# A change to a kernel

A Trainium2 kernel in raw Bass. Each change is traced through the code before it is run; then its result is given, and at the end why.

## The inputs

From the reference program:

~~~python
kernel_name = 'mk_perceiver_d2_seqx_r8_117eb7'
~~~

The reference program's inputs, by name, type and shape:

~~~text
x: float32 [2, 128, 128]
ctx_1024: float32 [2, 2048, 128]
mask_BxS2_ik0: int32 [2, 2048]
L0_xattn_Wq: float32 [128, 128]
L0_xattn_bq: float32 [128]
L0_xattn_Wk: float32 [128, 128]
L0_xattn_bk: float32 [128]
L0_xattn_Wv: float32 [128, 128]
L0_xattn_bv: float32 [128]
L0_xattn_Wo: float32 [128, 128]
L0_xattn_bo: float32 [128]
L0_attn_Wq: float32 [128, 128]
L0_attn_Wk: float32 [128, 128]
L0_attn_Wv: float32 [128, 128]
L0_attn_Wo: float32 [128, 128]
L0_ffn_Wr: float32 [128, 8]
L0_ffn_br: float32 [8]
L0_ffn_W1: float32 [8, 128, 512]
L0_ffn_b1: float32 [8, 512]
L0_ffn_W2: float32 [8, 512, 128]
L0_ffn_b2: float32 [8, 128]
L1_xattn_Wq: float32 [128, 128]
L1_xattn_Wkv: float32 [128, 256]
L1_xattn_Wproj: float32 [128, 128]
L1_xattn_bproj: float32 [128]
L1_attn_W_in: float32 [128, 512]
L1_attn_b_in: float32 [512]
L1_attn_conv_w: float32 [256, 1, 4]
L1_attn_conv_b: float32 [256]
L1_attn_W_bc: float32 [256, 512]
L1_attn_b_bc: float32 [512]
L1_attn_log_decay: float32 [256]
L1_attn_W_out: float32 [256, 128]
L1_attn_b_out: float32 [128]
L1_ffn_w_gate: float32 [512, 128]
L1_ffn_w_up: float32 [512, 128]
L1_ffn_w_down: float32 [128, 512]
~~~

## The kernel

This version passes the check below. Parts that the changes do not touch are left out, as marked.

~~~python
import concourse.bass as bass
from concourse import mybir
from contextlib import ExitStack
import numpy as np
ALU = mybir.AluOpType
ACT = mybir.ActivationFunctionType
AX = mybir.AxisListType
F32 = mybir.dt.float32
BF16 = mybir.dt.bfloat16
I32 = mybir.dt.int32
U32 = mybir.dt.uint32
P = 128
B = 2
H, DH = 16, 8
G = 4
J = H // G
CTX = 2048
NT = CTX // P
NS = 2
E, SLOTS, CAP = 8, 32, 20
HC = 4
# ... lines 22 to 28 stand in the diff
LAST = (1, 2, 3, 0)
def columns(**widths):
    at, out = 0, {}
    for name, w in widths.items():
        out[name] = (at, at + w)
        at += w
    return out, at
FIRST, FIRST_W = columns(wq=P, wk=P, wv=P, bq=1, bk=1, ctx=B * P)
CONST, CONST_W = columns(ident=P, causal=P, causalT=P, before=P, cos=P, sin=P, scaled=J, row=J, row16=J * G, slot=SLOTS, tile=1,
                         batch=B, expert=E)
CONSTB, CONSTB_W = columns(ident=P, causal=P, causalT=P, before=P)
SELF, SELF_W = columns(wq=P, wqs=P, wk=P, wks=P, wv=P, wo=P)
ROWS, ROWS_W = columns(bv=P, bo=P, br=E, bproj=P, bout=P, cb=P)
MOE, MOE_W = columns(wr=E, b1=E * HC, b2=2 * P)
CROSS, CROSS_W = columns(wq=P, wk=P, wv=P, wo=P)
SCAN, SCAN_W = columns(win=4 * P, bin=4, cw=8, cb=2, bbc=4, ld=2, wout=2 * P, wbc=8 * P)
FFN, FFN_W = columns(gate=4 * P, up=4 * P, down=4 * P)
def program(nc, d):
    with ExitStack() as ctx:
# ... lines 48 to 52 left out
        def sem(name):
            if name not in made:
                made[name] = ctx.enter_context(nc.semaphore(name))
            return made[name]
        EACH = dict(qd=(0, 2, 3), kt=(0, 1, 3), kb=(0, 0, 0), mj=(0, 0, 0), os=(0, 0, 0), z=(0, 0, 0), att=(0, 0, 0), attT=(0, 0, 0),
                    at=(0, 0, 0), mq=(0, 2, 4), qb=(0, 0, 0), qs=(0, 4, 8), ks=(0, 4, 8),
                    ex=(0, 4, 8))
        def upto(p, name, n, unit=0):
            return n if unit >= B else EACH.get(name, (0, 2, 4))["ABD".index(p[0])] + n
        X = sb("X", [P, B, P])
# ... lines 63 to 82 left out
        headed = part(const, CONST, "scaled")
# ... lines 84 to 95 left out
        QT = sb("QT", [P, B, P])
        KT = sb("KT", [P, B * NS, P])
        QB = sb("QB", [P, B, J, P])
# ... lines 99 to 204 left out
        sh = sb("sh", [P, B])
        banks = ps("banks", [P, 8, 512])
        S = banks[:, 0:4, :]
        T = banks[:, 4:6, :]
        O = banks[:, 6, :]
        D = banks[:, 7, :]
        def bank(half, g):
            return banks[:, 4 * half + g, :]
# ... lines 213 to 255 left out
        def _(e):
# ... lines 257 to 275 left out
            def spread_queries(p, batches):
                for b in batches:
                    e.wait_ge(sem("qt"), upto(p, "qt", b + 1))
                    e.tensor_tensor(QB[:, b, :, :], QT[:, b, :].unsqueeze(1).to_broadcast([P, J, P]),
                                    headed.unsqueeze(2).to_broadcast([P, J, P]), ALU.mult).then_inc(sem("qb"), 1)
            power(0)
            e.wait_ge(sem("qd"), upto("A_", "qd", B))
# ... lines 283 to 290 left out
            spread_queries("D_", range(B))
# ... lines 292 to 298 left out
            for m in range(3):
# ... lines 300 to 304 left out
                e.tensor_scalar(wtmp[:, :], wtmp[:, :], MAGIC, 1.0, ALU.subtract, ALU.min).then_inc(sem("w_round"), 1)
# ... lines 306 to 316 left out
        def _(e):
            e.dma_start(const[:, :], d["const"]).then_inc(sem("const_in"), 16)
            e.wait_ge(sem("const_in"), 16)
            e.activation(constb[:, :], const[:, 0:CONSTB_W], ACT.Copy).then_inc(sem("constb"), 1)
            def exps(p, u, half, order, bias=0.0):
                for k, g in enumerate(order):
                    e.wait_ge(sem(f"ks{u}"), upto(p, "ks", k + 1, u))
                    e.activation(PX[:, u, g, :], bank(half, g), ACT.Exp, bias=bias).then_inc(sem(f"ex{u}"), 1)
            def heads_out(p, b, source):
                e.wait_ge(sem("pv"), upto(p, "pv", b + 1))
                e.activation(OS[:, b, :], source, ACT.Copy).then_inc(sem("os"), 1)
            def heads_turned(p, b, source):
                e.wait_ge(sem("attT"), upto(p, "attT", b + 1))
                e.activation(AT[:, b, :], source, ACT.Copy).then_inc(sem("at"), 1)
# ... lines 331 to 333 left out
            def values_out(v, b, source):
                out = v[:, b, :].rearrange("p (g x) -> p g x", g=G)[:, :, 0:32 * J].rearrange("p g (j x) -> p g j x", j=J)
                e.activation(out[:, :, :, 0:DH], source.rearrange("p (g j d) -> p g j d", g=G, j=J), ACT.Copy)\
                    .then_inc(sem("va"), 1)
            def xn_transposed(n, b):
                e.wait_ge(sem("xn_t"), B * n + b + 1)
                e.activation(tile(xnT, b), T[:, b, 0:P], ACT.Copy).then_inc(sem("xnT"), 1)
            def queries_of_A(b):
                xn_transposed(0, b)
                e.wait_ge(sem("A_q"), b + 1)
                e.activation(QT[:, b, :], T[:, b, P:2 * P], ACT.Identity,
                             bias=part(first, FIRST, "bq")).then_inc(sem("qt"), 1)
            e.wait_ge(sem("A_k"), 1)
            e.activation(KT[:, 0:B, :].rearrange("p b k -> p (b k)"), O[:, 0:B * P], ACT.Identity,
                         bias=part(first, FIRST, "bk")).then_inc(sem("kt"), 1)
            queries_of_A(0)
            queries_of_A(1)
            e.wait_ge(sem("pool_zero"), 7)
            e.wait_ge(sem("A_v"), B)
            for b in range(B):
                values_out(VA, b, S[:, 1, b * P:(b + 1) * P])
            attention("A_")
            for b in range(B):
# ... lines 357 to 366 stand in the diff
            xn_transposed(2, 0)
            e.wait_ge(sem("D_v"), 1)
            for s in range(B * NS):
                e.activation(VX[:, s, :, 0:DH], S[:, 1, s * P:(s + 1) * P].rearrange("p (h d) -> p h d", d=DH),
                             ACT.Copy).then_inc(sem("va"), 1)
            xn_transposed(2, 1)
            e.wait_ge(sem("C_lg"), 1)
            e.activation(lg[:, :, :], lg[:, :, :], ACT.Exp).then_inc(sem("C_exp"), 1)
            e.wait_ge(sem("late_in"), 32)
            e.activation(avec[:, 0:2], part(scanw, SCAN, "ld"), ACT.Exp).then_inc(sem("decay_exp"), 1)
            for b in range(B):
                e.wait_ge(sem("C_buf"), b + 1)
                e.activation(buf[:, :, b, :], T[:, b, 0:E * SLOTS].rearrange("p (e s) -> p e s", e=E),
                             ACT.Copy).then_inc(sem("C_bufs"), 1)
            e.wait_ge(sem("C_ct"), 1)
            e.activation(combT[:, :, :, :].rearrange("p b h t -> p (b h t)"), D[:, :], ACT.Copy).then_inc(sem("C_cts"), 1)
            def weight_sums():
                e.wait_ge(sem("late_in"), 32)
                for m in range(3):
                    if m:
                        e.wait_ge(sem("wabs"), m)
                    e.activation(wjunk[:, :], ffn[:, m * HC * P:(m + 1) * HC * P], ACT.Abs,
                                 accum_out=wabs[:, m:m + 1]).then_inc(sem("wabs"), 1)
            weight_sums()
            for i in range(4):
                e.wait_ge(sem("C_hb"), i + 1)
                t = hid[:, 2 * i:2 * i + 2, :, :]
                e.activation(t, t, ACT.Relu).then_inc(sem("C_h"), 1)
            e.wait_ge(sem("D_masks"), 1)
            e.activation(biasR[:, :, :].rearrange("p t k -> p (t k)"), T[:, 0, :], ACT.Copy).then_inc(sem("D_bias"), 1)
# ... lines 397 to 403 stand in the diff
            e.wait_ge(sem("D_bias"), 2)
            exps("D_", 0, 0, range(G), biasK[:, 0:1])
            exps("D_", 1, 0, range(G), biasK[:, 1:2])
            heads_out("D_", 0, bank(0, 0))
            exps("D_", 2, 1, range(G), biasK[:, 2:3])
            exps("D_", 3, 0, LAST, biasK[:, 3:4])
            heads_turned("D_", 0, bank(1, 2)[:, 0:P])
            heads_out("D_", 1, bank(1, 0))
            heads_turned("D_", 1, bank(0, 2)[:, 0:P])
            with e.If(many > NS):
                for b in range(B):
                    n = e.value_load(cnti[0:1, b:b + 1], min_val=0, max_val=NT)
                    with e.Fori(0, NT) as i:
                        with e.If(n > i):
                            e.wait_ge(sem(f"g_shift{b}"), i + 1)
                            e.activation(gal[:, :], gal[:, :], ACT.Exp)
                            t = PR[:, 0:2, :, :].rearrange("p a j k -> p (a j k)")
                            e.activation(t, t, ACT.Exp).then_inc(sem(f"g_exp{b}"), 1)
                    e.wait_ge(sem(f"g_attT{b}"), 1)
                    e.activation(AT[:, b, :], T[:, 1, 0:P], ACT.Copy).then_inc(sem("g_at"), 1)
# ... lines 424 to 430 left out
            for ct in range(2):
                e.wait_ge(sem("E_g"), ct + 1)
                e.activation(thg[:, ct, :], S[:, 2 + ct, 0:B * P], ACT.Tanh, scale=0.5,
                             bias=bgh[:, ct:ct + 1]).then_inc(sem("E_thg"), 1)
            e.wait_ge(sem("E_convp"), 1)
            e.activation(th[:, 1, :], T[:, 0, 0:B * P], ACT.Tanh, scale=0.5).then_inc(sem("E_th"), 1)
            e.wait_ge(sem("E_conv"), 1)
            e.activation(th[:, 0, :], conv[:, :, :].rearrange("p b t -> p (b t)"), ACT.Tanh,
                         scale=0.5).then_inc(sem("E_th"), 1)
            for b in range(B):
                e.wait_ge(sem("F_gate"), 2 * b + 1)
                e.wait_ge(sem("F_ch"), 1)
                e.activation(thf[:, b, :], S[:, 2 * b, :], ACT.Tanh, scale=ch[:, b:b + 1]).then_inc(sem("F_th"), 1)
            e.wait_ge(sem("F_hqt"), 1)
            e.activation(hqT[:, 0, :, :].rearrange("p h t -> p (h t)"),
                         T[:, 0, :].bitcast(BF16)[:, 0:HC * P], ACT.Copy).then_inc(sem("F_hqs"), 1)
        @block.vector
        def _(e):
# ... lines 449 to 457 left out
            def residual(p, b):
                source = S[:, b, 0:P] if p == "C_" else bank(b, 3)[:, 0:P]
# ... lines 460 to 468 left out
            def normalise(n, b):
                e.wait_ge(sem("rstd"), B * n + b + 1)
                e.tensor_scalar(xn[:, b, :], X[:, b, :], mv[:, b, 0:1], rstd[:, b:b + 1], ALU.subtract,
                                ALU.mult).then_inc(sem("xn"), 1)
            def greatest(p, u, half, out):
                for k in range(2):
                    e.wait_ge(sem(f"qs{u}"), upto(p, "qs", 2 * k + 2, u))
# ... lines 476 to 478 left out
                    last.then_inc(sem(f"mx{u}"), 1)
            def shifts(p, b, source):
                e.wait_ge(sem("mt"), upto(p, "mt", b + 1))
                e.tensor_tensor(EX[:, b, :, :], source.unsqueeze(1).to_broadcast([P, J, P]),
                                rowed.unsqueeze(2).to_broadcast([P, J, P]), ALU.mult).then_inc(sem("sh"), 1)
            def normalised(p, b, source, scale_by=None):
                e.wait_ge(sem("z"), upto(p, "z", b + 1))
                z = source.rearrange("p (h r) -> p h r", h=H)
                link(e.reciprocal(RSUM[:, b, :], z[:, :, DH]))
                r = RSUM[:, b, :].unsqueeze(2).to_broadcast([P, H, DH])
                if scale_by is None:
                    e.tensor_tensor(att[:, b, :, :], z[:, :, 0:DH], r, ALU.mult).then_inc(sem("att"), 1)
                else:
                    e.scalar_tensor_tensor(att[:, b, :, :], z[:, :, 0:DH], scale_by[:, b:b + 1], r, ALU.mult,
                                           ALU.mult).then_inc(sem("att"), 1)
            def spread_queries(p, b):
                e.wait_ge(sem("qt"), upto(p, "qt", b + 1))
                e.tensor_tensor(QB[:, b, :, :], QT[:, b, :].unsqueeze(1).to_broadcast([P, J, P]),
                                headed.unsqueeze(2).to_broadcast([P, J, P]), ALU.mult).then_inc(sem("qd"), 1)
            def greatest_of_keys(p, b, halves):
                for k in halves:
                    e.wait_ge(sem(f"qs{b}"), upto(p, "qs", 2 * k + 2 if b == 0 else 4 - k, b))
                    e.tensor_reduce(R[:, b, 2 * k:2 * k + 2, 0:J * G],
                                    banks[:, 4 * b + 2 * k:4 * b + 2 * k + 2, :].rearrange("p g (c i) -> p g c i", i=32),
                                    AX.X, ALU.max, negate=True, apply_transpose=True).then_inc(sem(f"mx{b}"), 1)
            def shifts_of_keys(p, b, source):
                e.wait_ge(sem("mt"), upto(p, "mt", b + 1))
                e.tensor_reduce(MQ[:, b, :], source.rearrange("p (k i) -> p i k", k=G), AX.X, ALU.min)\
                    .then_inc(sem("mq"), 1)
                e.wait_ge(sem("mq"), upto(p, "mq", b + 1))
                e.tensor_tensor(EX[:, b, :, :].rearrange("p j (c i) -> p (j c) i", i=32),
                                MQ[:, b, :].unsqueeze(1).to_broadcast([P, J * G, 32]),
                                rowed16.unsqueeze(2).to_broadcast([P, J * G, 32]), ALU.mult).then_inc(sem("sh"), 1)
            def divided(p, b):
                e.wait_ge(sem("sum"), upto(p, "sum", b + 1))
                link(e.reciprocal(RC[:, b, :], bank(b, 1)[:, 0:P]))
                e.wait_ge(sem("pv"), upto(p, "pv", b + 1))
                e.tensor_tensor(AT[:, b, :], bank(b, 2)[:, 0:P], RC[:, b, :], ALU.mult).then_inc(sem("on"), 1)
# ... lines 517 to 524 stand in the diff
                    between()
                divided(p, 0)
                first_batch(p)
                normalise(n, 0)
                divided(p, 1)
                if ahead:
                    ahead(0)
                residual(p, 1)
                moments(1)
                if ahead:
                    ahead(1)
                normalise(n, 1)
            def first_batch(p):
                residual(p, 0)
                moments(0)
            def both_batches(p, n, factor=None):
                if factor is None:
                    e.wait_ge(sem("out"), upto(p, "out", B))
# ... lines 543 to 564 left out
            def spread(p, t):
                e.tensor_tensor(KB[:, t, :, :], KT[:, t, :].unsqueeze(1).to_broadcast([P, J, P]),
                                headed.unsqueeze(2).to_broadcast([P, J, P]), ALU.mult).then_inc(sem("kb"), 1)
# ... lines 568 to 573 left out
            def kept_counts():
                e.wait_ge(sem("act_t"), 1)
                e.tensor_copy(lstin[:, :, :].rearrange("p b j -> p (b j)"), D[0:1, 0:B * NT])
                e.tensor_copy(cnti[:, :], D[0:1, B * NT:B * NT + B])
                e.tensor_reduce(most[:, :], D[0:1, B * NT:B * NT + B], AX.X, ALU.max)
                e.tensor_copy(cnt[:, :], D[:, B * NT:B * NT + B]).then_inc(sem("listed"), 1)
            def tile_list():
# ... lines 581 to 588 left out
                link(e.tensor_scalar(idf[:, :, :], lst[:, :, :], 1.0, 1.0, ALU.max, ALU.subtract))
# ... lines 590 to 594 left out
            for b in range(B):
                moments(b)
            for b in range(B):
                normalise(0, b)
            kept_tiles()
            for b in range(B):
                spread_queries("A_", b)
            kept_counts()
            e.wait_ge(sem("pool_zero"), 7)
            cs = const[:, CONST["cos"][0]:CONST["sin"][1]].rearrange("p (k t) -> p k t", k=2)
            def rotate(b, k):
                source = ((S[:, 0, :], S[:, 2, :]) if b == 0 else (O, D))[k]
                out = (KT, QT)[k][:, b, :]
                e.wait_ge(sem(("B_k", "B_q")[k]), b + 1)
                link(e.tensor_tensor(rope[:, k, :, :], source[:, 0:2 * P].rearrange("p (k t) -> p k t", k=2), cs, ALU.mult))
                e.tensor_tensor(out, rope[:, k, 0, :], rope[:, k, 1, :], ALU.add).then_inc(sem(("kt", "qt")[k]), 1)
            def ahead_of_B(k):
# ... lines 612 to 620 stand in the diff
                link(e.tensor_scalar(wmean[:, :], biasK[:, 8:11], 1.0 / (HC * P * P), EPS, ALU.mult, ALU.max))
                e.reciprocal(wscale[:, :], wmean[:, :]).then_inc(sem("wscale"), 1)
            def decay_vector():
                e.wait_ge(sem("decay_exp"), 1)
                link(e.tensor_scalar(avec[:, 0:2], avec[:, 0:2], 1.0, None, ALU.add))
                e.reciprocal(avec[:, 2:4], avec[:, 0:2]).then_inc(sem("avec"), 1)
            def keys_of_D():
                for b in range(B):
                    for s in range(NS):
                        t = b * NS + s
                        e.wait_ge(sem("maskS_in"), 16 * B * NS)
                        link(e.tensor_scalar(keepS[:, t, :], maskS[:, t, :], 0.0, have[:, b, s:s + 1], ALU.not_equal,
                                             ALU.mult))
                        e.tensor_scalar(biasS[0:1, t, :], keepS[:, t, :], 1.0, -NEG, ALU.subtract, ALU.mult)\
                            .then_inc(sem("D_mask"), 1)
                e.wait_ge(sem("kt"), upto("D_", "kt", 1))
                for t in range(B * NS):
                    spread("D_", t)
            attention("B_", 2, late=late_of_B)
# ... lines 640 to 642 left out
            e.tensor_tensor(lg[:, :, :], L, lmax[:, :].unsqueeze(2).to_broadcast([P, B, E]), ALU.subtract)\
# ... lines 644 to 664 left out
            e.tensor_scalar(far[:, :, :], oh[:, :, :], 1.0, -2.0 * P, ALU.subtract, ALU.mult)
# ... lines 666 to 687 left out
            for b in range(B):
                e.wait_ge(sem("C_y"), b + 1)
                e.tensor_tensor(ysb[:, b, :, :].rearrange("p h c -> p (h c)"), (O, D)[b][:, 0:2 * P],
# ... lines 691 to 694 left out
            def general(b):
# ... lines 696 to 700 left out
                with e.Fori(0, NT) as i:
                    with e.If(n > i):
# ... lines 703 to 705 left out
                        e.tensor_scalar(gbias[0:1, :], gkeep[:, :], 1.0, -NEG, ALU.subtract, ALU.mult)
                        e.wait_ge(sem(f"g_kv{b}"), i + 1)
                        e.tensor_tensor(gKB[:, :, :], T[:, 0, 0:P].unsqueeze(1).to_broadcast([P, J, P]),
                                        headed.unsqueeze(2).to_broadcast([P, J, P]), ALU.mult)
# ... lines 710 to 717 left out
                        e.tensor_tensor(gal[:, :], gm[:, :], gmn[:, :], ALU.subtract)
                        e.drain()
                        e.tensor_copy(gm[:, :], gmn[:, :])
                        e.tensor_tensor(PR[:, 0:2, :, :].rearrange("p a j k -> p (a j) k"), sc,
                                        gmn[:, :].unsqueeze(2).to_broadcast([P, H, P]), ALU.subtract)\
# ... lines 723 to 742 left out
            def joined(b):
                e.wait_ge(sem(f"mx{NS * b}"), upto("D_", "mx", 2, NS * b))
                e.wait_ge(sem(f"mx{NS * b + 1}"), upto("D_", "mx", 2, NS * b + 1))
                e.tensor_tensor(R[:, b, :, 0:J], MX[:, b, 0, :, :], MX[:, b, 1, :, :], ALU.min).then_inc(sem("D_mj"), 1)
            for b in range(B):
# ... lines 748 to 750 left out
                shifts("D_", b, bank(b, 3)[:, 0:P])
            normalised("D_", 0, bank(1, 1), nanf)
            normalised("D_", 1, bank(0, 1), nanf)
# ... lines 754 to 761 left out
            for k in range(3):
# ... lines 763 to 766 left out
                else:
                    ins.then_inc(sem("E_conv"), 1)
# ... lines 769 to 786 left out
            def output(ct, ready):
                e.wait_ge(sem("dve_step"), ready)
                e.wait_ge(sem("E_c"), ct + 1)
                e.scalar_tensor_tensor(gated[:, ct, :], (O, D)[ct][:, 0:B * P], bbc2[:, ct:ct + 1], thg[:, ct, :], ALU.add,
# ... lines 791 to 799 left out
            def quantise(src, peak, factor, scale, tmp, out, done):
                link(e.tensor_scalar(factor, peak, EPS, 1.0 / 127.0, ALU.max, ALU.mult))
                link(e.reciprocal(scale, factor))
                rounded = [step(e.tensor_scalar(tmp[:, b, :], src[:, b, :], scale[:, b:b + 1], MAGIC, ALU.mult, ALU.add))
                           for b in range(B)]
                for b in range(B):
                    e.wait_ge(sem("dve_step"), rounded[b])
                    e.tensor_scalar(out[:, b, :], tmp[:, b, :], MAGIC, 127.0, ALU.subtract, ALU.min).then_inc(sem(done), 1)
# ... lines 808 to 831 left out
            quantise(hm, hmax[:, :], kd[:, :], sh[:, :], thf, hq, "F_hq")
# ... lines 833 to 837 left out
            for b in range(B):
                e.wait_ge(sem("F_out"), b + 1)
                e.scalar_tensor_tensor(X[:, b, :], (O, D)[b][:, 0:P], kd[:, b:b + 1], X[:, b, :], ALU.mult, ALU.add)\
                    .then_inc(sem("x_out"), 1)
        @block.tensor
        def _(e):
# ... lines 844 to 848 left out
            def keep_warm(where, spare=S[:, 3, :]):
                for _ in range(WARM[where]):
                    mm(spare.rearrange("p (j k) -> p j k", j=J), onesb[:, :],
                       onesb[:, :].unsqueeze(1).to_broadcast([P, J, P]))
            def query_scores(p, b, t, half, groups):
                for g in groups:
                    last = e.matmul(bank(half, g), quarter(QT, g)[:, b, :],
                                    quarter(KB, g)[:, t, :, :].rearrange("p j k -> p (j k)"), start=False, stop=True,
                                    tile_position=(32 * g, 0), skip_group_check=True)
                    last.then_inc(sem(f"qs{t}"), 1)
            def key_scores(b, t, half, groups, first):
                for g in groups:
                    e.matmul(bank(half, g), quarter(KT, g)[:, t, :],
                             quarter(QB, g)[:, b, :, :].rearrange("p j k -> p (j k)"), start=first, stop=False,
                             tile_position=(32 * g, 0), skip_group_check=True)
            def subtract(p, b, t, half, groups):
                for g in groups:
                    e.matmul(bank(half, g), quarter(ones, g)[:, :],
                             quarter(EX, g)[:, b, :, :].rearrange("p j k -> p (j k)"), start=False, stop=True,
                             tile_position=(32 * g, 0), skip_group_check=True).then_inc(sem(f"ks{t}"), 1)
            def causal(half, g, name):
                mm(bank(half, g).rearrange("p (j k) -> p j k", j=J), identb,
                   part(constb, CONSTB, name).unsqueeze(1).to_broadcast([P, J, P]), stop=False)
# ... lines 872 to 889 left out
            def project(p, b, wo, brow):
                out = bank(b, 3)[:, 0:P]
# ... lines 892 to 895 left out
            def greatest_turned(p, b, out):
                e.transpose(out[:, 0:P], R[:, b, :, :].rearrange("p g r -> p (g r)"), ident).then_inc(sem("mt"), 1)
            def scores(p, b, groups):
                for g in groups:
                    e.matmul(bank(b, g), quarter(KT, g)[:, b, :], quarter(QB, g)[:, b, :, :].rearrange("p j k -> p (j k)"),
                             start=False, stop=False, tile_position=(32 * g, 0), skip_group_check=True)\
                        .then_inc(sem(f"qs{b}"), 1)
            def sums(p, b, g):
                e.wait_ge(sem(f"ex{b}"), upto(p, "ex", max(g + 1, 2), b))
                for j in range(J):
                    last = e.matmul(bank(b, 1)[32 * j:32 * j + 32, 0:P], oneg[:, 32 * g:32 * g + 32],
                                    PX[:, b, g, j * P:(j + 1) * P], start=(g == 0), stop=(g == G - 1),
                                    tile_position=(0, 32 * j), skip_group_check=True)
                if g == G - 1:
                    last.then_inc(sem("sum"), 1)
            def weigh(p, b, v, g):
                e.wait_ge(sem(f"ex{b}"), upto(p, "ex", max(g + 1, 3), b))
                for j in range(J):
                    last = e.matmul(bank(b, 2)[32 * j:32 * j + 32, 0:P], v[:, b, 32 * (g * J + j):32 * (g * J + j) + 32],
                                    PX[:, b, g, j * P:(j + 1) * P], start=(g == 0), stop=(g == G - 1),
                                    tile_position=(0, 32 * j), skip_group_check=True)
                if g == G - 1:
                    last.then_inc(sem("pv"), 1)
            def bias_of_projection(b, brow):
                if brow is not None:
                    mm(bank(b, 3)[:, 0:P], ones[0:1, :], brow, stop=False)
            def project_heads(p, b, wo, brow):
                e.wait_ge(sem("on"), upto(p, "on", b + 1))
                mm(bank(b, 3)[:, 0:P], AT[:, b, :], wo, start=(brow is None)).then_inc(sem("out"), 1)
            def attention(p, v, wo, brow, late=None, ahead=None, beside=None):
# ... lines 926 to 956 stand in the diff
                for g in range(2):
                    weigh(p, 1, v, g)
                project_heads(p, 0, wo, brow)
                for g in range(2, G):
                    sums(p, 1, g)
                for g in range(2, G):
                    weigh(p, 1, v, g)
                bias_of_projection(1, brow)
                if ahead:
                    ahead()
                project_heads(p, 1, wo, brow)
                if beside:
                    beside()
            e.wait_ge(sem("pool_const"), 4)
            keep_warm("start")
            e.wait_ge(sem("first_in"), 16)
            fctx = part(first, FIRST, "ctx")
            mm(O[:, 0:B * P], part(first, FIRST, "wk"), fctx).then_inc(sem("A_k"), 1)
            e.wait_ge(sem("rows_in"), 16)
            e.wait_ge(sem("const_in"), 16)
            def values_of_A(b):
# ... lines 978 to 985 stand in the diff
            values_of_A(1)
# ... lines 987 to 992 stand in the diff
            e.wait_ge(sem("va"), upto("A_", "va", B))
            causal(0, 1, "causalT")
            e.wait_ge(sem("qt"), upto("A_", "qt", B))
            e.wait_ge(sem("kt"), upto("A_", "kt", 1))
            for g in range(1, G - 1):
                causal(1, g, "causalT")
            e.wait_ge(sem("listed"), 1)
            causal(1, G - 1, "causalT")
            e.wait_ge(sem("attn_in"), 48)
            def projection_of_B(b, k):
                out = ((S[:, 0, :], S[:, 2, :]) if b == 0 else (O, D))[k]
                for m, w in enumerate((("wk", "wks"), ("wq", "wqs"))[k]):
                    last = mm(out[:, m * P:(m + 1) * P], part(selfw, SELF, w), tile(xnT, b))
                last.then_inc(sem(("B_k", "B_q")[k]), 1)
            def values_of_B(b):
                mm(T[:, b, P:2 * P], tile(xnT, b), part(selfw, SELF, "wv")).then_inc(sem("B_v"), 1)
            def ahead_of_B():
                keep_warm("A_norm", bank(0, 1))
                norm_t(1, 0)
                e.wait_ge(sem("xnT"), B + 1)
                projection_of_B(0, 0)
            def beside_B():
                projection_of_B(0, 1)
                values_of_B(0)
                for g in (1, 3):
                    causal(0, g, "causalT")
                e.wait_ge(sem("kt"), upto("B_", "kt", 1))
# ... lines 1020 to 1038 stand in the diff
                norm_t(2, 0)
                for s in range(B * NS):
                    last = mm(S[:, 1, s * P:(s + 1) * P], ctxS[:, s, :], part(cross, CROSS, "wv"))
                last.then_inc(sem("D_v"), 1)
            attention("A_", VA, woA[:, :], part(rows, ROWS, "bo"), ahead=ahead_of_B, beside=beside_B)
            attention("B_", VB, part(selfw, SELF, "wo"), None, late=late_of_B, ahead=ahead_of_C)
            e.wait_ge(sem("moe_in"), 16)
            for b in range(B):
                if b:
                    keep_warm("B_norm", T[:, 0, :])
                    norm_t(2, b)
                e.wait_ge(sem("xnT"), 2 * B + b + 1)
                mm(S[:, 2, b * E:(b + 1) * E], tile(xnT, b), part(moe, MOE, "wr"), stop=False)
                last = mm(S[:, 2, b * E:(b + 1) * E], ones[0:1, :], part(rows, ROWS, "br"), start=False)
            last.then_inc(sem("C_logits"), 1)
            keep_warm("C_route", T[:, 1, :])
            e.wait_ge(sem("C_oh"), B)
# ... lines 1056 to 1062 left out
            for b in range(B):
                for h in range(2):
                    q = 2 * b + h
                    last = e.transpose(D[:, q * P:(q + 1) * P],
# ... lines 1067 to 1069 left out
            e.wait_ge(sem("kt"), upto("D_", "kt", 1))
            e.wait_ge(sem("va"), upto("D_", "va", B * NS))
# ... lines 1072 to 1085 left out
            for b in range(B):
                for h in range(2):
                    if b == 0:
                        e.wait_ge(sem("C_h"), 2 * h + 2)
                        e.wait_ge(sem("w2_in"), 32)
                    for hc in range(HC):
                        for j in range(4):
                            ex = 4 * h + j
                            last = e.matmul((O, D)[b][32 * j:32 * j + 32, h * P:(h + 1) * P],
                                            hid[:, ex, hc, b * SLOTS:(b + 1) * SLOTS], w2[:, ex * HC + hc, :],
                                            start=(hc == 0), stop=(hc == HC - 1), tile_position=(0, 32 * j),
                                            skip_group_check=True)
                last.then_inc(sem("C_y"), 1)
            for b in range(B):
                e.wait_ge(sem("C_ys"), b + 1)
                for h in range(2):
                    last = mm(S[:, b, 0:P], combT[:, b, h, :], ysb[:, b, h, :], start=(h == 0), stop=(h == 1))
                last.then_inc(sem("C_out"), 1)
            keep_warm("C_norm")
# ... lines 1105 to 1113 stand in the diff
                with e.Fori(0, NT) as i:
                    with e.If(n > i):
                        e.wait_ge(sem(f"gctx_in{b}"), i * 16 + 16)
                        e.wait_ge(sem(f"g_acc{b}"), i + 1)
                        mm(T[:, 0, 0:P], part(cross, CROSS, "wk"), gctx[:, :])
                        mm(T[:, 0, P:2 * P], gctx[:, :], part(cross, CROSS, "wv")).then_inc(sem(f"g_kv{b}"), 1)
                        e.wait_ge(sem(f"g_kvs{b}"), i + 2)
                        for g in range(G):
                            mm(S[:, g, :].rearrange("p (j k) -> p j k", j=J), onesb[:, :],
                               gbias[:, :].unsqueeze(1).to_broadcast([P, J, P]), stop=False)
                            last = e.matmul(S[:, g, :], quarter(QT, g)[:, b, :],
                                            quarter(gKB, g)[:, :, :].rearrange("p j k -> p (j k)"), start=False,
                                            stop=True, tile_position=(32 * g, 0), skip_group_check=True)
                        last.then_inc(sem(f"g_scores{b}"), 1)
                        e.wait_ge(sem(f"g_exp{b}"), i + 1)
                        for half in range(2):
                            if half:
                                e.wait_ge(sem(f"g_ts{b}"), 2 * i + 1)
                            for k in range(8):
                                last = e.transpose(T[:, k // 4, (k % 4) * P:(k % 4 + 1) * P], PR[:, half, k, :], ident)
                            last.then_inc(sem(f"g_t{b}"), 1)
                        e.wait_ge(sem(f"g_ts{b}"), 2 * i + 2)
                        for h in range(H):
                            last = mm(S[:, 0, h * (DH + 1):(h + 1) * (DH + 1)], PT[:, h // 8, h % 8, :], gV[:, h, :])
                        last.then_inc(sem(f"g_pv{b}"), 1)
                e.wait_ge(sem(f"g_att{b}"), 1)
                e.transpose(T[:, 1, 0:P], att[:, b, :, :].rearrange("p h d -> p (h d)"), ident).then_inc(sem(f"g_attT{b}"), 1)
                e.wait_ge(sem("g_at"), b + 1)
            def kept_query(b, t, half, groups):
                e.wait_ge(sem("kb"), upto("D_", "kb", t + 1))
                for g in groups:
                    e.matmul(bank(half, g).rearrange("p (j k) -> p j k", j=J), onesb[32 * g:32 * g + 1, :],
                             biasR[32 * g:32 * g + 1, t, :].unsqueeze(1).to_broadcast([1, J, P]), start=True, stop=False,
                             tile_position=(32 * g, 0), skip_group_check=True)
                query_scores("D_", b, t, half, groups)
            e.wait_ge(sem("qt"), upto("D_", "qt", 1))
# ... lines 1150 to 1155 stand in the diff
            key_scores(0, 0, 0, range(G - 1), True)
            kept_query(1, 2, 1, range(G))
            e.wait_ge(sem("sh"), upto("D_", "sh", 1))
            subtract("D_", 0, 0, 0, range(G - 1))
            key_scores(0, 0, 0, (G - 1,), True)
            subtract("D_", 0, 0, 0, (G - 1,))
            for k, pair in enumerate(((0, 1), (2, 3))):
                e.wait_ge(sem("mx2"), upto("D_", "mx", k + 1, 2))
                kept_query(1, 3, 1, pair)
                e.wait_ge(sem("ex0"), upto("D_", "ex", 2 * k + 2, 0))
                key_scores(0, 1, 0, pair, True)
                subtract("D_", 0, 1, 0, pair)
            e.wait_ge(sem("va"), upto("D_", "va", B * NS))
            values("D_", 0, bank(0, 0), VX, (0, 1), range(G)).then_inc(sem("pv"), 1)
            e.wait_ge(sem("D_mj"), 2)
            greatest_turned("D_", 1, bank(1, 3))
            key_scores(1, 2, 1, range(G - 1), True)
            e.wait_ge(sem("sh"), upto("D_", "sh", 2))
            subtract("D_", 1, 2, 1, range(G - 1))
            key_scores(1, 2, 1, (G - 1,), True)
            subtract("D_", 1, 2, 1, (G - 1,))
            key_scores(1, 3, 0, LAST[:3], True)
            subtract("D_", 1, 3, 0, LAST[:3])
            e.wait_ge(sem("os"), upto("D_", "os", 1))
            key_scores(1, 3, 0, LAST[3:], True)
            subtract("D_", 1, 3, 0, LAST[3:])
            e.wait_ge(sem("ex2"), upto("D_", "ex", 2, 2))
            turn_heads("D_", 0, bank(1, 1))
            values("D_", 1, bank(1, 0), VX, (2, 3), LAST[:2])
            turn_back("D_", 0, bank(1, 2))
            values("D_", 1, bank(1, 0), VX, (2, 3), LAST[2:]).then_inc(sem("pv"), 1)
            turn_heads("D_", 1, bank(0, 1))
            turn_back("D_", 1, bank(0, 2))
# ... lines 1189 to 1194 left out
            keep_warm("D_norm", S[:, 1, :])
# ... lines 1196 to 1209 left out
            keep_warm("E_conv", D)
            wbc = part(scanw, SCAN, "wbc")
            for ct in range(2):
                e.wait_ge(sem("E_su"), 2)
                for kt in range(2):
                    last = mm(T[:, ct, 0:B * P], wbc[:, kt * 512 + ct * P:kt * 512 + (ct + 1) * P], su[:, kt, :],
                              start=(kt == 0), stop=(kt == 1))
                last.then_inc(sem("E_b"), 1)
            for ct in range(2):
                for kt in range(2):
                    last = mm((O, D)[ct][:, 0:B * P], wbc[:, kt * 512 + (2 + ct) * P:kt * 512 + (3 + ct) * P], su[:, kt, :],
                              start=(kt == 0), stop=(kt == 1))
                last.then_inc(sem("E_c"), 1)
            keep_warm("E_gate", S[:, 1, :])
# ... lines 1224 to 1226 left out
            for kt in range(2):
                e.wait_ge(sem("E_y"), kt + 1)
                for b in range(B):
                    last = mm(S[:, b, 0:P], gated[:, kt, b * P:(b + 1) * P], wout[:, kt * P:(kt + 1) * P], start=False,
                              stop=(kt == 1))
                    if kt:
                        last.then_inc(sem("E_out"), 1)
            keep_warm("E_norm")
# ... lines 1235 to 1248 left out
            for b in range(B):
                e.wait_ge(sem("F_hqs") if b == 0 else sem("F_xqs"), b + 1)
                for hc in range(HC):
                    last = mm((O, D)[b][:, 0:P], hqT[:, b, hc, :], wq3[:, 2, hc * P:(hc + 1) * P], start=(hc == 0), stop=(hc == HC - 1))
                last.then_inc(sem("F_out"), 1)
def constants():
# ... lines 1255 to 1260 left out
    put("causal", np.where(r[None, :] > r[:, None], NEG, 0.0))
    put("causalT", np.where(r[:, None] > r[None, :], NEG, 0.0))
# ... lines 1263 to 1275 left out
def layout(i):
# ... lines 1277 to 1294 left out
    a["first"] = pack(FIRST, FIRST_W, dict(
# ... lines 1296 to 1300 left out
    a["selfw"] = pack(SELF, SELF_W, dict(wq=wqT, wqs=wqT[:, swap], wk=wkT, wks=wkT[:, swap], wv=i["L0_attn_Wv"].T,
                                         wo=heads(i["L0_attn_Wo"].T)))
    a["rows"] = pack(ROWS, ROWS_W, dict(bv=i["L0_xattn_bv"], bo=i["L0_xattn_bo"], br=i["L0_ffn_br"],
# ... lines 1304 to 1307 left out
    a["moe"] = pack(MOE, MOE_W, dict(wr=i["L0_ffn_Wr"], b1=b1, b2=b2))
    a["w1"] = i["L0_ffn_W1"].transpose(1, 0, 2)
    a["w2"] = i["L0_ffn_W2"].reshape(E * HC, P, P).transpose(1, 0, 2)
    a["cross"] = pack(CROSS, CROSS_W, dict(wq=i["L1_xattn_Wq"], wk=i["L1_xattn_Wkv"][:, 0:P],
                                           wv=i["L1_xattn_Wkv"][:, P:2 * P], wo=i["L1_xattn_Wproj"]))
    a["scanw"] = pack(SCAN, SCAN_W, dict(
# ... lines 1314 to 1316 left out
    a["ffn"] = pack(FFN, FFN_W, dict(gate=i["L1_ffn_w_gate"].T, up=i["L1_ffn_w_up"].T,
# ... lines 1318 to 1330 left out
~~~

## The check

Each version is built for the chip and then run in the instruction-level simulator with its race detector on. The run must end, and the outputs must be finite and agree with the reference within bounds. A version can fail by a data race, a semaphore race, a deadlock, NaN or inf, wrong values, a read of memory that it has not written, or a refusal by the build. The simulator fills memory that was never written with NaN and refuses most reads of bytes that still belong to an earlier tile.

## Change 1, to the kernel above

~~~diff
--- before.py
+++ after.py
@@ -22,7 +22,7 @@
 EPS = 1e-5
 SCALE = DH ** -0.5
 NEG = -1e30
-WARM = dict(A_greatest=5, A_second=2, C_route=8, start=9, A_norm=4, B_norm=4, C_norm=9, D_norm=8, E_conv=4, E_gate=2, E_norm=12)
+WARM = dict(A_greatest=5, A_second=4, C_route=7, B_keys=3, B_queries=3, C_first=2, C_second=3, C_third=4, D_greatest=6,  start=14, A_in=3, A_xn=3, A_query=3, A_norm=4, B_norm=6, C_norm=7, D_norm=8, E_conv=4, E_gate=2, E_norm=12)
 ZEROED = 10
 MAGIC = 1.5 * 2 ** 23
 VG = H // G * 32 + DH
@@ -357,10 +357,6 @@
                 xn_transposed(1, b)
                 e.wait_ge(sem("B_v"), b + 1)
                 values_out(VB, b, T[:, b, P:2 * P])
-            for j in range(J):
-                e.wait_ge(sem("qt"), upto("B_", "qt", 2))
-                last = e.activation(QB[:, 1, j, :], QT[:, 1, :], ACT.Copy, scale=headed[:, j:j + 1])
-            last.then_inc(sem("qa"), 1)
             attention("B_")
             e.wait_ge(sem("D_k"), 1)
             e.activation(KT[:, :, :].rearrange("p t k -> p (t k)"), S[:, 0, :], ACT.Copy).then_inc(sem("kt"), 1)
@@ -397,7 +393,6 @@
             e.activation(biasK[:, :], T[:, 1, 0:12], ACT.Copy).then_inc(sem("D_bias"), 1)
             for b in range(B):
                 xn_transposed(3, b)
-            for b in range(B):
                 e.wait_ge(sem("D_q"), b + 1)
                 e.activation(QT[:, b, :], T[:, b, P:2 * P], ACT.Copy).then_inc(sem("qt"), 1)
             many = e.value_load(most[0:1, 0:1], min_val=0, max_val=NT)
@@ -517,8 +512,10 @@
             def attention(p, n, between=None, late=None, ahead=None):
                 greatest_of_keys(p, 0, (0, 1))
                 if late:
-                    late()
+                    late(0)
                 shifts_of_keys(p, 0, bank(1, 0)[:, 0:P])
+                if late:
+                    late(1)
                 greatest_of_keys(p, 1, (1, 0))
                 shifts_of_keys(p, 1, bank(0, 0)[:, 0:P])
                 if between:
@@ -612,9 +609,10 @@
                 rotate(0, k)
                 if k:
                     spread_queries("B_", 0)
-            def late_of_B():
-                for k in range(2):
-                    rotate(1, k)
+            def late_of_B(k):
+                rotate(1, k)
+                if k:
+                    spread_queries("B_", 1)
             attention("A_", 1, between=tile_list, ahead=ahead_of_B)
             def weight_scales():
                 e.wait_ge(sem("D_bias"), 2)
@@ -926,31 +924,47 @@
                 e.wait_ge(sem("qd"), upto(p, "qd", 1))
                 scores(p, 0, range(G))
                 if late:
-                    late()
+                    late(0)
+                    e.wait_ge(sem("mx0"), upto(p, "mx", 2, 0))
+                    greatest_turned(p, 0, bank(1, 0))
+                    late(1)
+                    e.wait_ge(sem("mq"), upto(p, "mq", 1))
+                    keep_warm("B_keys", bank(1, 0))
+                    causal(1, 0, "causalT")
+                    e.wait_ge(sem("sh"), upto(p, "sh", 1))
+                    subtract(p, 0, 0, 0, range(G))
+                    late(2)
+                    e.wait_ge(sem("qd"), upto(p, "qd", 2))
+                    scores(p, 1, range(G))
                 else:
                     e.wait_ge(sem("qd"), upto(p, "qd", 2))
-                scores(p, 1, range(1, G))
-                keep_warm("A_greatest", bank(1, 0))
-                e.wait_ge(sem("mx0"), upto(p, "mx", 2, 0))
-                greatest_turned(p, 0, bank(1, 0))
-                e.wait_ge(sem("mq"), upto(p, "mq", 1))
-                causal(1, 0, "causalT")
-                scores(p, 1, (0,))
-                e.wait_ge(sem("sh"), upto(p, "sh", 1))
-                subtract(p, 0, 0, 0, range(G))
+                    scores(p, 1, range(1, G))
+                    keep_warm("A_greatest", bank(1, 0))
+                    e.wait_ge(sem("mx0"), upto(p, "mx", 2, 0))
+                    greatest_turned(p, 0, bank(1, 0))
+                    e.wait_ge(sem("mq"), upto(p, "mq", 1))
+                    causal(1, 0, "causalT")
+                    scores(p, 1, (0,))
+                    e.wait_ge(sem("sh"), upto(p, "sh", 1))
+                    subtract(p, 0, 0, 0, range(G))
+                e.wait_ge(sem("va"), upto(p, "va", B))
                 e.wait_ge(sem("ex0"), upto(p, "ex", 1, 0))
                 keep_warm("A_second", bank(0, 0))
+                soon = G if late else 2
+                for g in range(soon):
+                    sums(p, 0, g)
                 e.wait_ge(sem("mx1"), upto(p, "mx", 2, 1))
                 greatest_turned(p, 1, bank(0, 0))
-                e.wait_ge(sem("va"), upto(p, "va", B))
-                for g in range(2):
-                    sums(p, 0, g)
+                if late:
+                    for g in range(G):
+                        weigh(p, 0, v, g)
                 e.wait_ge(sem("sh"), upto(p, "sh", 2))
                 subtract(p, 1, 1, 1, range(G))
-                for g in range(2, G):
-                    sums(p, 0, g)
-                for g in range(G):
-                    weigh(p, 0, v, g)
+                if not late:
+                    for g in range(soon, G):
+                        sums(p, 0, g)
+                    for g in range(G):
+                        weigh(p, 0, v, g)
                 bias_of_projection(0, brow)
                 for g in range(2):
                     sums(p, 1, g)
@@ -978,8 +992,10 @@
                 mm(S[:, 1, b * P:(b + 1) * P], tile(fctx, b), part(first, FIRST, "wv"), stop=False)
                 mm(S[:, 1, b * P:(b + 1) * P], ones[0:1, :], part(rows, ROWS, "bv"), start=False).then_inc(sem("A_v"), 1)
             values_of_A(0)
+            keep_warm("A_in", D)
             for b in range(B):
                 norm_t(0, b)
+            keep_warm("A_xn", D)
             for b in range(B):
                 e.wait_ge(sem("xnT"), b + 1)
                 mm(T[:, b, P:2 * P], part(first, FIRST, "wq"), tile(xnT, b)).then_inc(sem("A_q"), 1)
@@ -987,6 +1003,7 @@
             e.wait_ge(sem("constb"), 1)
             for g in (0, 2, 3):
                 causal(0, g, "causalT")
+            keep_warm("A_query", D)
             e.wait_ge(sem("act"), 2)
             mm(D[0:1, 0:B * NT], actv[:, :], ident[0:B * NT, 0:B * NT])
             mm(D[:, B * NT:B * NT + B], ones[0:B * NT, :], actb[:, :]).then_inc(sem("act_t"), 1)
@@ -1020,19 +1037,22 @@
                 causal(0, 0, "causalT")
                 e.wait_ge(sem("qt"), upto("B_", "qt", 1))
                 causal(0, 2, "causalT")
-            def late_of_B():
+            def late_of_B(k):
+                if k == 1:
+                    e.wait_ge(sem("va"), upto("B_", "va", B))
+                    causal(1, 1, "causalT")
+                    e.wait_ge(sem("kt"), upto("B_", "kt", 2))
+                    causal(1, 2, "causalT")
+                    return
+                if k == 2:
+                    e.wait_ge(sem("qt"), upto("B_", "qt", 2))
+                    causal(1, 3, "causalT")
+                    return
                 norm_t(1, 1)
                 e.wait_ge(sem("xnT"), 2 * B)
                 projection_of_B(1, 0)
                 projection_of_B(1, 1)
                 values_of_B(1)
-                e.wait_ge(sem("va"), upto("B_", "va", B))
-                causal(1, 1, "causalT")
-                e.wait_ge(sem("kt"), upto("B_", "kt", 2))
-                causal(1, 2, "causalT")
-                e.wait_ge(sem("qt"), upto("B_", "qt", 2))
-                causal(1, 3, "causalT")
-                e.wait_ge(sem("qa"), 1)
             def ahead_of_C():
                 e.wait_ge(sem("ctxS_in"), 16 * B * NS)
                 mm(S[:, 0, :], part(cross, CROSS, "wk"), ctxS[:, :, :].rearrange("p s k -> p (s k)")).then_inc(sem("D_k"), 1)
@@ -1105,9 +1125,10 @@
             e.wait_ge(sem("D_bias"), 2)
             for b in range(B):
                 norm_t(3, b)
-            for b in range(B):
+                keep_warm("C_first")
                 e.wait_ge(sem("xnT"), 3 * B + b + 1)
                 mm(T[:, b, P:2 * P], part(cross, CROSS, "wq"), tile(xnT, b)).then_inc(sem("D_q"), 1)
+                keep_warm(("C_second", "C_third")[b])
             many = e.value_load(most[0:1, 0:1], min_val=0, max_val=NT)
             def general(b):
                 n = e.value_load(cnti[0:1, b:b + 1], min_val=0, max_val=NT)
@@ -1150,6 +1171,8 @@
             kept_query(0, 0, 0, range(G))
             e.wait_ge(sem("qt"), upto("D_", "qt", B))
             kept_query(0, 1, 1, range(G))
+            e.wait_ge(sem("mx0"), upto("D_", "mx", 2, 0))
+            keep_warm("D_greatest", bank(0, 0))
             e.wait_ge(sem("D_mj"), 1)
             greatest_turned("D_", 0, bank(0, 3))
             e.wait_ge(sem("qb"), upto("D_", "qb", B))
~~~

### Trace

1. Hunks, in order.
- WARM: new counts and the new keys B_keys, B_queries, C_first, C_second, C_third, D_greatest, A_in, A_xn, A_query.
- ACT, B: the writes of QB[:, 1] and the `qa` increment go.
- ACT, layer D: xnT copy and QT copy merge into one loop over b; `xnT`, `D_q`, `qt`.
- DVE `attention`: `late()` becomes `late(0)` before `shifts_of_keys` of batch 0 and `late(1)` after it.
- DVE `late_of_B(k)`: `rotate(1, k)`, plus `spread_queries("B_", 1)` at k=1; QB[:, 1], `qd`.
- PE `attention`: a separate branch for `late`; banks 0 to 7, `mx0`, `mt`, `mq`, `sh`, `qd`, `qs1`, `va`; sums and weigh moved.
- PE, A: warm matmuls into D (bank 7), three times.
- PE `late_of_B(k)`: split in three; the `qa` wait goes.
- PE, C to D: loops merged, warm matmuls into S[:, 3].
- PE, D: wait on `mx0`, warm matmuls into bank 0.

2. WARM names. The new calls use "B_keys", "A_in", "A_xn", "A_query", "C_first", "C_second", "C_third" and "D_greatest"; all are keys. B_queries has no printed use, which is harmless.

3. `qd` count. Is the wait `upto("B_", "qd", 2)` reachable? EACH gives base 2 for B, so the wait is for 4. DVE increments it twice in A, once by `ahead_of_B(1)` and once by the new `spread_queries("B_", 1)`: total 4. The D base of 3 now disagrees with 4, but the printed D code waits on `qb`, not `qd`. Closed for printed lines.

4. QB[:, 1], new writer DVE. The readers in A are `scores("A_", 1, ...)`, four matmuls that each increment `qs1`. DVE has itself waited for `upto("A_", "qs", 4, 1)` = 4 in `greatest_of_keys`, so the overwrite is ordered. Its input QT[:, 1] comes from `rotate(1, 1)`, and `spread_queries` waits `qt` at 2+2 = 4, which that rotate supplies. Closed by that wait. With `qa` gone, neither a printed increment nor a printed wait of it remains.

5. Does the new B order deadlock? PE: `late(0)` makes `B_k` and `B_q` reach 2. DVE: greatest of batch 0, then `rotate(1, 0)`, then waits `mt`. PE waits `mx0` (given before that), transposes, giving `mt`. DVE does `mq` and `sh`. PE `late(1)` waits `va`, and `kt` at 1+2 = 3, supplied by `rotate(1, 0)`. PE waits `mq` and `sh`, both available. DVE then runs `rotate(1, 1)` and the spread; PE `late(2)` waits `qt` 4, then `qd` 4. No cycle. After that DVE needs `qs1` and PE supplies it.

6. Bank 4 in B: `greatest_turned(p, 0, bank(1, 0))` now precedes the `va` wait. ACT reads T[:, 0, P:2P], the same bank, in `values_out(VB, 0, ...)`. Can they overlap? PE passed `xnT` at 2*B = 4, and that increment is on ACT's copy for batch 1, which follows `values_out(VB, 0)` in ACT's queue. The Trainium skill's PSUM page calls the ScalarE queue strict FIFO, so the later copy's completion covers the earlier read. Bank 5 is written only after the `va` wait in `late(1)`. Bank 6 (O) follows `kt` 3 and bank 7 (D) follows `qt` 4, the two rotates that read O and D. Closed.

7. Bank 4 again: DVE reads the transposed maxima in `shifts_of_keys`, whose reduction increments `mq`. PE waits `mq`, then warms and runs `causal(1, 0, ...)`. The mask then restarts the bank with mm's default start, as in the other branch. Ordered.

8. Scores of batch 1 in B. Old order for both layers: `scores(p, 1, range(1, G))`, later `scores(p, 1, (0,))`, that is groups 1, 2, 3, 0. New order in the `late` branch: `scores(p, 1, range(G))`, that is groups 0, 1, 2, 3. Each matmul ends with `.then_inc(sem(f"qs{b}"), 1)`. With base 4 in B, `qs1` reads:
- 5 after group 0, bank 4
- 6 after group 1, bank 5
- 7 after group 2, bank 6
- 8 after group 3, bank 7
Does the reader match that order?

9. The reader is `greatest_of_keys(p, 1, (1, 0))`, unchanged. Its wait is `upto(p, "qs", 2 * k + 2 if b == 0 else 4 - k, b)`. First trip k=1: 4 - 1 = 3, plus base 4, so `qs1` >= 7. It then reduces `banks[:, 4 * b + 2 * k:4 * b + 2 * k + 2, :]` = banks 6 and 7. In the old order the third increment meant groups 1, 2 and 3 were done, so both banks were complete. In the new order value 7 means groups 0, 1 and 2; group 3 is still to write bank 7. Second trip k=0: `qs1` >= 8, banks 4 and 5, safe.

10. Does another wait cover bank 7? DVE's preceding waits are `mt` for batch 0, `mq` for batch 0, `B_q` 2 and `qt` 4, all satisfied before PE starts these scores, because PE waits for `qd` 4 first. PE waits for nothing from DVE between group 2 and group 3. So the matmul on bank 7 and the VectorE reduction of banks 6 and 7 are unordered. `causal(1, 3, ...)` has started bank 7, so an early read would also take mask-only values. The PSUM page says an access by TensorE and VectorE to one bank and quadrant at once is a collision, and asks for a semaphore guard by bank. The suspicion stands: a race.

11. A keeps order 1, 2, 3, 0, so its k=1 wait for 3 fits banks 6 and 7. For batch 0 the waits are 2 and 4 with order 0 to 3, banks 0, 1 and then 2, 3; this fits.

12. Moved sums and weigh in B. `sums(p, 0, g)` writes bank 1 after `ex0` reaches base + max(g+1, 2); ACT has then read banks 0 and 1. `weigh` writes bank 2 after at least 3 exps. `greatest_turned(p, 1, bank(0, 0))` follows `ex0`. The exps of batch 0 depend only on `ks0`, already issued. Closed.

13. Warm matmuls. D in A: the printed readers of bank 7 there come after `act_t`, and the act matmuls follow the warm ones on the same engine. S[:, 3] between norms: the preceding `keep_warm("C_norm")` uses the same default bank. Bank 0 in D follows `mx0` at 4+2 = 6, hence after both reductions of unit 0, and `key_scores(..., True)` restarts it. Merged D loops: ACT order xnT, QT per batch matches PE order norm_t, wq per batch; no cycle.

14. Weighing: step 9 is the only fault found, and it holds on every schedule since no chain orders the pair. It is met in B's attention, before any output. The forecast is a data race on PSUM bank 7 between the group 3 score matmul and the reduction over banks 6 and 7; wrong maxima would be only its consequence.

Verdict before the run: it fails with a data race (chance of passing: 4 in 100).

### Result

The version failed with a data race.

~~~text
PsumBankConflict: PSUM bank conflict (core 0): DVE READ(banks) and the earlier PE WRITE(banks) both use PSUM bank 7, partitions 0-31, and nothing orders them: the earlier instruction is PE instruction #177 and engine DVE is only synchronized with PE instructions through #176.
Prior Instruction I-1346 :  PE Matmult out=[dt.float32@banks_set+3584:[[4096, 128], [1, 512]]] in=[dt.float32@QB_set+98816:[[1024, 32], [1, 512]], dt.float32@KT_set+49280:[[512, 32], [1, 128]]] start_tensor_calc=False stop_tensor_calc=False tile_size=(32, 128) tile_position=(96, 0)  update:S[qs1]++1
Current Instruction I-686 : DVE TensorReduce wait:S[qs1]>=7 out=[dt.float32@R_set+192:[[256, 128], [32, 2], [1, 16]]] in=[dt.float32@banks_set+3072:[[4096, 128], [32, 32], [1, 32]]] op=AluOpType.max axis=AxisListType.X apply_transpose=True negate=True  update:S[mx1]++1
~~~

## Trying a fix

Step 9 found it: the reduction I-686 with `S[qs1]>=7` is released through PE #176, group 2, while I-1346, #177 at `tile_position=(96, 0)`, is group 3 writing bank 7. One repair is to make 7 cover groups 2 and 3; issuing group 0 last does, as A does.

~~~diff
--- before.py
+++ after.py
@@ -936,5 +936,5 @@
                     late(2)
                     e.wait_ge(sem("qd"), upto(p, "qd", 2))
-                    scores(p, 1, range(G))
+                    scores(p, 1, LAST)
                 else:
                     e.wait_ge(sem("qd"), upto(p, "qd", 2))
~~~

With `LAST` = (1, 2, 3, 0), `qs1` reaches 7 after group 3, so banks 6 and 7 are finished; 8 then covers banks 4 and 5. All four masks precede these scores, including `causal(1, 0, "causalT")`, so group 0 may go last. The counts stay the same and A is untouched. The remaining risk is a second fault hidden behind this one, in the moved sums or in layer D's warm matmuls; the printed waits appear to cover both. Chance of passing: 90 in 100.

The patched version passed the check.

The run confirms that producer order was the fault and that the check meets no second one; it was not run on a chip. The patch cures the race: `qs1` value 7 now comes from group 3. It adds no wait and keeps the rest of the change, giving up only the order 0 to 3 for batch 1. In B, a wait of 4 instead of 3 at k=1 would also do, by the code, but would start that reduction after all four matmuls.

## Why change 1 failed

The rule comes from the code: a count on a shared semaphore stands for particular banks only in the producer's order. The passing kernel was protected by issuing `range(1, G)` and then `(0,)`, so the increment that `4 - k` awaits first came from group 3.

A chip is exposed too (not run): where the two accesses meet in time, the PSUM page gives a collision, in which colliding reads return wrong data. An early read would also miss that group's scores.

The trace in hindsight. Steps 8 to 10 decided it, and the message names the same bank and wait value. Step 7 rested on the default start of `mm`, and step 13 on the unprinted part of `greatest`. The patched version keeps the rest of the change, so its pass settles for the check the doubts closed in steps 3 to 7, 12 and 13: the `qd` count of 4, the removed `qa`, the split `late_of_B`, the moved sums and the warm matmuls. Step 6 is false in one sentence: bank 5 is written before the `va` wait too, since `values_of_B(1)` in `late_of_B(0)` writes `T[:, 1, P:2 * P]`. What the wait orders is the mask `causal(1, 1, "causalT")`, so the conclusion of the step stands.

To carry over. When a change reorders instructions that increment one semaphore, list which accesses each value stands for, and compare every waiter's count and slice with that list, separately for each place where the producer order differs. Where a waiter's count does not cover the conflicting accesses to its slice, it is a race unless another wait or an explicit drain orders them.
